# A change to a kernel

A Trainium2 kernel in raw Bass. Each change is traced through the code before it is run; then its result is given, and at the end why.

## The inputs

From the reference program:

~~~python
kernel_name = 'mk_gps_d2_gnn_r16_a4d18e'
~~~

The reference program's inputs, by name, type and shape:

~~~text
x: float32 [3125, 256]
src: int32 [50000]
dst: int32 [50000]
edge_attr_384: float32 [50000, 384]
L0_gnn_Wq: float32 [256, 256]
L0_gnn_bq: float32 [256]
L0_gnn_Wk: float32 [256, 256]
L0_gnn_bk: float32 [256]
L0_gnn_Wv: float32 [256, 256]
L0_gnn_bv: float32 [256]
L0_gnn_Wskip: float32 [256, 256]
L0_gnn_bskip: float32 [256]
L0_gnn_Wgate: float32 [1, 768]
L0_gnn_bgate: float32 [1]
L0_gnn_ln_w: float32 [256]
L0_gnn_ln_b: float32 [256]
L0_gnn_prelu_a: float32 []
L0_mix_Wqkv: float32 [256, 768]
L0_mix_Wproj: float32 [256, 256]
L0_mix_bproj: float32 [256]
L0_mix_ln_g: float32 [256]
L0_mix_ln_b: float32 [256]
L0_mix_Wg1: float32 [256, 64]
L0_mix_bg1: float32 [64]
L0_mix_Wg2: float32 [64, 256]
L0_mix_bg2: float32 [256]
L0_ffn_Wr: float32 [256, 8]
L0_ffn_br: float32 [8]
L0_ffn_W1: float32 [8, 256, 256]
L0_ffn_b1: float32 [8, 256]
L0_ffn_g1: float32 [8, 256]
L0_ffn_be1: float32 [8, 256]
L0_ffn_m1: float32 [8, 256]
L0_ffn_v1: float32 [8, 256]
L0_ffn_W2: float32 [8, 256, 256]
L0_ffn_b2: float32 [8, 256]
L0_ffn_g2: float32 [8, 256]
L0_ffn_be2: float32 [8, 256]
L0_ffn_m2: float32 [8, 256]
L0_ffn_v2: float32 [8, 256]
L0_ffn_Wo: float32 [8, 256, 256]
L0_ffn_bo: float32 [8, 256]
L1_gnn_W_edge: float32 [256, 384]
L1_gnn_b_edge: float32 [256]
L1_gnn_W_node: float32 [256, 256]
L1_gnn_b_node: float32 [256]
L1_gnn_base_weight: float32 [256, 256]
L1_gnn_spline_weight: float32 [256, 256, 7]
L1_gnn_spline_scaler: float32 [256, 256]
L1_mix_w_qkv: float32 [768, 256, 5]
L1_mix_bn_gamma: float32 [768]
L1_mix_bn_beta: float32 [768]
L1_mix_w_dw: float32 [768, 1, 5]
L1_mix_w_pw: float32 [768, 32, 1]
L1_mix_w_res: float32 [256, 512, 1]
L1_mix_b_res: float32 [256]
L1_ffn_W1: float32 [256, 1024]
L1_ffn_b1: float32 [1024]
L1_ffn_Wg: float32 [1024, 8]
L1_ffn_bg: float32 [8]
L1_ffn_Wd: float32 [8, 1024, 256]
L1_ffn_bd: float32 [8, 256]
~~~

## The kernel

This version passes the check below. Parts that the changes do not touch are left out, as marked.

~~~python
from contextlib import ExitStack
import numpy as np
import concourse.bass as bass
from concourse import mybir
from concourse.alu_op_type import AluOpType as ALU
F32 = mybir.dt.float32
I32 = mybir.dt.int32
I16 = mybir.dt.int16
BF16 = mybir.dt.bfloat16
F32R = mybir.dt.float32r
ACT = mybir.ActivationFunctionType
AX = mybir.AxisListType
P = 128
N = 3125
NT = -(-N // P)
NP = NT * P
F = 256
FT = F // P
U = 5
# ... lines 20 to 26 left out
ET = -(-E // P) + G
ET += -ET % ROW_TILES
EP = ET * P
NOWHERE = 1 << 20
SLOTS = 2 * NT - 1
# ... lines 32 to 34 left out
LINE = 1 << LINE_BITS
LINES = 64
# ... lines 37 to 55 left out
MIN_NORM = 1e-15
MAX_NORM = 1.0 - 1e-5
REACH = float(np.arctanh(MAX_NORM))
XQ = 8
HID = 1024
HT = HID // P
MC = 768
MT = MC // P
MG = 2 * MC // 96
class Chain:
    def __init__(self, eng, sem):
        self.eng, self.sem, self.n, self.base = eng, sem, 0, 0
    def __call__(self, ins):
        self.n += 1
        ins.then_inc(self.sem, 1)
        self.eng.wait_ge(self.sem, self.base + self.n)
    def enter(self, i, per):
        self.start, self.base, self.per = self.n, i * per, per
    def leave(self, passes):
        assert self.n - self.start == self.per, (self.n - self.start, self.per)
# ... lines 76 to 82 stand in the diff
        self.ctx.close()
    def sb(self, name, shape, dt=F32):
        return self.ctx.enter_context(self.nc.sbuf_tensor(f"{self.name}_{name}", shape, dt))
# ... lines 86 to 102 stand in the diff
    c(nc.vector.tensor_tensor(work[:], even, odd, ALU.subtract))
    c(nc.vector.tensor_scalar(mv[:, :, 0], mv[:, :, 0], 0.5, None, ALU.mult))
# ... lines 105 to 108 left out
def front(nc, a, m, banks):
    R = ET // ROW_TILES
# ... lines 111 to 113 left out
    with Stage(nc, "front") as st:
# ... lines 115 to 124 left out
        spare = keys[:, NT:SLOTS].rearrange("p t f -> p (t f)")
# ... lines 126 to 134 left out
        block = st.sb("block", [R, 2, G])
# ... lines 136 to 142 left out
        begin = st.sb("begin", [R, 1])
        change = st.sb("change", [R, G], BF16)
        before = st.sb("before", [R, R])
# ... lines 146 to 154 left out
        own, counted, added, begun, listed, worded, steps_kept = (
            st.sem(x) for x in ("own", "counted", "added", "begun", "listed", "worded", "steps_kept"))
# ... lines 157 to 171 left out
        with nc.Block() as whole:
# ... lines 173 to 236 left out
            def _(pe):
# ... lines 238 to 262 left out
                for t in range(NT):
# ... lines 264 to 266 left out
                    if t == COUNT - 1:
# ... lines 268 to 270 left out
                        nc.tensor.matmul(banks[7][0:1, TOTAL_AT:TOTAL_AT + 1], sums[0:R - 1, 0:1], one[0:R - 1], start=True, stop=True).then_inc(added, 1)
# ... lines 272 to 279 left out
            def _(act):
                def root(n):
                    act.wait_ge(var_ready, n + 1)
                    nc.scalar.activation(rstd[:, tiles(n)], mv[:, tiles(n), 1], ACT.Sqrt).then_inc(std_ready, 1)
# ... lines 284 to 309 left out
            def _(dve):
# ... lines 311 to 319 left out
                def normal(n):
                    dve.wait_ge(std_ready, n + 1)
                    c(nc.vector.reciprocal(rstd[:, tiles(n)], rstd[:, tiles(n)]))
                    for t in range(n * U, (n + 1) * U):
                        nc.vector.tensor_scalar(m.rows[:, t], m.x[:, t], mv[:, t, 0:1], rstd[:, t:t + 1], ALU.subtract, ALU.mult).then_inc(rows_ready, 1)
# ... lines 325 to 407 left out
def last_round(eng, m, many=UN):
    at = 3 if many == RING else 1
    return eng.value_load(m.rounds[0:1, at:at + 1], min_val=FEWEST[many] - 1, max_val=STEPS // many - 1)
def rounds_of(eng, m, many=UN):
# ... lines 412 to 417 left out
EARLY_BESIDE_SCANS = (9, 8, 5)
# ... lines 419 to 424 left out
def early_product(nc, m, bank, fill):
    kind, first, last = fill
# ... lines 427 to 434 left out
def early_copy(nc, m, bank, fill):
    kind, first, last = fill
    return nc.scalar.activation(early_rows(m, fill), bank[:, 0:(last - first) * F].rearrange("p (t f n) -> p t f n", f=FT, n=P), ACT.Copy)
def edge_scores(nc, a, m, banks):
    with Stage(nc, "scores") as st:
# ... lines 440 to 445 left out
        spare = m.area[:, 0:UN * G * P + 2 * G * F + G * 2 * F]
# ... lines 447 to 485 left out
        def numbers(u):
# ... lines 487 to 492 left out
        with nc.Block() as block:
# ... lines 494 to 529 left out
            def _(act):
# ... lines 531 to 546 left out
                def raise_keys(n, c):
                    act.wait_ge(shift, 1)
                    at = kT[:, c, bass.ds(n * CH, CH)]
                    nc.scalar.activation(at, at, ACT.Exp, bias=top[:, c:c + 1],
                                         accum_out=totals[:, c, bass.ds(n, 1)]).then_inc(exps, 1)
# ... lines 552 to 625 left out
            def _(pool):
                pool.wait_ge(m.qv_stored[U - 1], 16 * TU)
                with pool.Fori(0, rounds_of(pool, m, RING)) as r:
                    for u in range(RING):
                        pool.wait_ge(index, r * RING + (u + 1))
                        pool.wait_ge(stored[u], r * 16 + 16)
                        pool.sem_inc(gathers, 1)
                        for g in range(u * G, (u + 1) * G):
                            nc.gpsimd.indirect_dma_start(
                                out=qv(u)[:, g - u * G, :], out_offset=None, in_=m.d_qv,
                                in_offset=bass.IndirectOffsetOnAxis(ap=ix[:, g:g + 1], axis=0)
                            ).then_inc(gathered[g], 16)
# ... lines 638 to 954 left out
def largest_scores(nc, a, m, banks):
    TR = ROW_TILES
    R = ET // TR
    ROW = TR * P
    with Stage(nc, "largest") as st:
# ... lines 960 to 972 left out
        loaded, own, rows, scans, turned, done, backs, kept = (
            st.sem(x) for x in ("loaded", "own", "rows", "scans", "turned", "done", "backs", "kept"))
        early_made, early_kept = st.sem("early_made"), st.sem("early_kept")
        def fills(part):
            first = sum(EARLY_BESIDE_SCANS[:part])
            return range(first, first + EARLY_BESIDE_SCANS[part])
        with nc.Block() as block:
            @block.sync
            def _(sp):
                for j, x in enumerate(("dst_scan", "before_scan", "after_scan")):
                    sp.dma_start(dst[:, j], a[x]).then_inc(loaded, 16)
                sp.wait_ge(loaded, 48)
            @block.gpsimd
            def _(pool):
                nc.gpsimd.memset(m.sums[:, 0:NT], 0.0)
                number_windows(nc, m)
            @block.tensor
            def _(pe):
# ... lines 991 to 995 left out
                for h in range(HEADS):
# ... lines 997 to 999 left out
                    tr.then_inc(rows, 1)
# ... lines 1001 to 1017 left out
            def _(act):
                def early(part):
                    for k in fills(part):
                        act.wait_ge(early_made, k + 1)
                        early_copy(nc, m, banks[5 + k % 3], EARLY_TILES[EARLY_IN_SCORES + k]).then_inc(early_kept, 1)
                for part in range(3):
                    early(part)
                for b in range(TR):
                    act.wait_ge(backs, b + 1)
                    nc.scalar.activation(m.probs[:].rearrange("p (r b) h -> p b r h", b=TR)[:, b],
                                         banks[b][:, 0:HEADS * R].rearrange("p (h r) -> p r h", h=HEADS), ACT.Copy)
            @block.vector
            def _(dve):
# ... lines 1031 to 1038 left out
                for h in range(HEADS):
                    dve.wait_ge(rows, h + 1)
# ... lines 1041 to 1068 left out
def unordered_scores(nc, a, m, st, S, wide):
    R, _, ROW = S.shape
    node_of = st.sb("node_of", [P, NT])
    to = st.sb("to", [P, ROW], I32)
# ... lines 1073 to 1079 left out
    named, kept, arrived, used, maxed, stored, own, indexed, taken, gathers = (
        st.sem(x) for x in ("named", "rows_kept", "arrived", "used", "maxed", "stored", "own2", "indexed", "taken", "gathers"))
    gathered = st.gather_sem("gathered")
    rows_begun = st.sem("rows_begun")
    with nc.Block() as block:
        @block.sync
        def _(sp):
            with sp.If(sp.value_load(m.unsorted[0:1, 0:1], min_val=0, max_val=1) > 0):
                sp.dma_start(m.d_rows, S[:].rearrange("r h e -> r (h e)")).then_inc(kept, 16)
                sp.wait_ge(kept, 16)
                with sp.Fori(0, R) as r:
                    sp.wait_ge(used, r + 1)
                    sp.dma_start(row.rearrange("p h e -> p (h e)"),
                                 m.d_rows[bass.ds(r, 1), :].to_broadcast([P, HEADS * ROW])).then_inc(arrived, 16)
                    sp.dma_start(to[:], a["dst_scan"][bass.ds(r, 1), :].to_broadcast([P, ROW])).then_inc(arrived, 16)
                sp.wait_ge(maxed, 1)
                sp.dma_start(m.d_best.rearrange("(t p) h -> p t h", p=P), best[:]).then_inc(stored, 16)
                sp.wait_ge(stored, 16)
        @block.gpsimd
        def _(pool):
            nc.gpsimd.iota(node_of[:], [[P, NT]], base=0, channel_multiplier=1,
                           allow_small_or_imprecise_dtypes=True).then_inc(named, 1)
            with pool.If(pool.value_load(m.unsorted[0:1, 0:1], min_val=0, max_val=1) > 0):
                pool.wait_ge(stored, 16)
                with pool.Fori(0, ET) as j:
                    pool.wait_ge(taken, j + 1)
                    pool.sem_inc(gathers, 1)
                    nc.gpsimd.tensor_copy(ix[:], index[:, bass.ds(j, 1)]).then_inc(indexed, 1)
                    pool.wait_ge(indexed, j + 1)
                    pool.sem_inc(gathers, 1)
                    nc.gpsimd.indirect_dma_start(out=got[:], out_offset=None, in_=m.d_best,
                                                 in_offset=bass.IndirectOffsetOnAxis(ap=ix[:], axis=0)).then_inc(gathered, 16)
        @block.vector
        def _(dve):
            with dve.If(dve.value_load(m.unsorted[0:1, 0:1], min_val=0, max_val=1) > 0):
# ... lines 1115 to 1119 left out
                dve.sem_inc(used, 1)
                with dve.Fori(0, R) as r:
# ... lines 1122 to 1137 left out
                    dve.sem_inc(used, 1)
# ... lines 1139 to 1150 left out
    for at, to in ((slice(0, half), slice(1, NT)), (slice(half, P), slice(0, NT - 1))):
        whole = m.sums[at, to, 0:wide]
        nc.vector.tensor_tensor(whole, whole, m.sums[at, NT:SLOTS, 0:wide], ALU.add)
def attention_sums(nc, a, m, banks):
    WIDE = F + HEADS
    with Stage(nc, "attend") as st:
# ... lines 1157 to 1166 left out
        with nc.Block() as block:
            @block.sync
            def _(sp):
                for j, x in enumerate(("gnn_bskip", "gnn_ln_w", "gnn_ln_b", "mix_bproj")):
                    sp.dma_start(m.vec[:, j], a[x]).then_inc(vec_loaded, 16)
                sp.dma_start(m.vec[:, 4:7], a["gnn_wgate"]).then_inc(vec_loaded, 16)
                sp.dma_start(m.vec[:, 7], a["gnn1_bnode"]).then_inc(vec_loaded, 16)
                sp.dma_start(m.bgate[:], a["gnn_bgate"]).then_inc(vec_loaded, 16)
                sp.dma_start(m.slope[:], a["gnn_slope"]).then_inc(vec_loaded, 16)
                sp.dma_start(m.first, m.d_steps[:, 0:2 * UN * AHEAD_STEPS]).then_inc(vec_loaded, 16)
                with sp.Fori(0, rounds_of(sp, m, RING)) as r:
                    for u in range(RING):
                        t, i = step_at(sp, m, r * RING + u)
# ... lines 1180 to 1185 stand in the diff
                act.sem_inc(multiplied, RING)
                act.wait_ge(diff, 3)
# ... lines 1188 to 1195 left out
                def round_of(r, word, more):
                    for u in range(RING):
                        if more or u + 1 < RING:
                            act.wait_ge(multiplied, r * RING + (u + 2))
                            distance(word, (u + 1) % RING, 0)
                            later = word_at(act, m, r * RING + (u + 2)) if more or u + 2 < RING else word
                            distance(word, (u + 1) % RING, 1)
                            word = later
# ... lines 1204 to 1215 left out
            def _(pool):
                pool.sem_inc(hots, RING)
                pool.sem_inc(weighted, RING)
                pool.sem_inc(kept, RING)
                nc.gpsimd.memset(m.sums[:, NT:SLOTS], 0.0).then_inc(cleared, 1)
                pool.wait_ge(exps, 1)
                with pool.Fori(0, rounds_of(pool, m, RING)) as r:
                    for u in range(RING):
                        s = pool.snap(r * RING + u)
                        t, i = step_at(pool, m, s)
                        pool.wait_ge(multiplied, s + 1)
                        nc.gpsimd.tensor_copy(pv[:, u, :, F:WIDE], m.probs[:, bass.ds(i, G), :]).then_inc(copied, 1)
# ... lines 1228 to 1280 left out
            def _(pe):
                with pe.Fori(0, rounds_of(pe, m, RING)) as r:
                    for u in range(RING):
                        s = pe.snap(r * RING + u)
                        pe.wait_ge(hots, s + (1 + RING))
                        pe.wait_ge(copied, s + 1)
                        pe.wait_ge(weighted, s + (1 + RING))
                        pe.wait_ge(kept, s + 1)
                        for g in range(G):
                            mm = nc.tensor.matmul(banks[u][:, 0:WIDE], hot[:, u, g * P:(g + 1) * P], pv[:, u, g],
                                                  start=g == 0, stop=g == G - 1)
                        mm.then_inc(multiplied, 1)
# ... lines 1293 to 1299 left out
def node_layers(nc, a, m, banks):
# ... lines 1301 to 1305 left out
    with Stage(nc, "nodes") as st:
# ... lines 1307 to 1327 left out
        junk = st.sb("junk", [P, F])
# ... lines 1329 to 1388 left out
        with nc.Block() as block:
            @block.sync
            def _(sp):
# ... lines 1392 to 1410 left out
                for j in range(IN_RING, AHEAD_STEPS):
                    edges_ahead(j)
                    store_ahead(j - IN_RING)
                    if j == IN_RING + 1:
                        for k, x in enumerate(("ffn_w1", "ffn_w2", "ffn_wo")):
# ... lines 1416 to 1418 left out
                for e in range(XQ):
# ... lines 1420 to 1423 left out
                    for k, x in enumerate(("ffn_w1", "ffn_w2", "ffn_wo") if e else ()):
                        sp.dma_start(W[e][:, k], a[x][e]).then_inc(wload[e], 16)
                    if e == 0:
# ... lines 1427 to 1432 stand in the diff
                        sp.dma_start(m.d_h[q * CH:(q + 1) * CH, :].rearrange("(t p) f -> p t f", p=P), h_row(q)).then_inc(h_stored, 16)
                    if q == TU - 2:
# ... lines 1435 to 1437 left out
                        for u in range(UN):
                            i = edge_tile(sp, sp.value_load(m.first[0:1, u:u + 1]))
# ... lines 1440 to 1445 left out
                for k, (_, at, t) in enumerate(pairs(TU - 1)):
# ... lines 1447 to 1465 left out
            def _(pool):
                for p in range(TU):
                    pool.wait_ge(x_back[p], 16)
                    if p:
                        pool.wait_ge(w_ready, p)
                    nc.gpsimd.tensor_tensor(m.x[:, tiles(p)], m.x[:, tiles(p)], bproj.unsqueeze(1).to_broadcast([P, U, F]), ALU.add).then_inc(x_biased, 1)
                    if p:
                        pool.wait_ge(var_a, p)
                        nc.gpsimd.memset(m.sums[:, tiles(p - 1)], 0.0)
                pool.wait_ge(var_a, TU)
                nc.gpsimd.memset(m.sums[:, tiles(TU - 1)], 0.0)
                pool.wait_ge(h_made, TU - 1)
                pool.wait_ge(h_stored, 16 * (TU - 1))
                for made_no in number_windows(nc, m):
                    made_no.then_inc(numbered, 1)
            @block.tensor
            def _(pe):
# ... lines 1483 to 1524 left out
                def turn(rows, sem):
# ... lines 1526 to 1601 left out
            def _(act):
# ... lines 1603 to 1627 left out
                for c, p, x, q in rounds():
                    for e in range(XQ):
                        if c < 0 and e in kept_before:
                            keep_ahead(*kept_before[e])
                            if e == 4:
                                act.wait_ge(std_bn, 1)
                                nc.scalar.activation(sc[:], sc[:], ACT.Sqrt).then_inc(std_bn, 1)
# ... lines 1635 to 1645 left out
                        if e == 0 and q is not None:
                            act.wait_ge(var_c, q + 1)
                            nc.scalar.activation(rstd[:, 2], mv[:, 2, :, 1], ACT.Sqrt).then_inc(std_c, 1)
# ... lines 1649 to 1651 left out
                        if e == 2 and p is not None:
                            act.wait_ge(var_a, p + 1)
                            nc.scalar.activation(rstd[:, 0], mv[:, 0, :, 1], ACT.Sqrt).then_inc(std_a, 1)
# ... lines 1655 to 1673 left out
            def _(dve):
# ... lines 1675 to 1706 left out
                for c, p, x, q in rounds():
                    for e in range(XQ):
                        if e == 0:
# ... lines 1710 to 1726 left out
                            if p is not None:
# ... lines 1728 to 1733 left out
                                for u in range(U):
                                    c_(nc.vector.scalar_tensor_tensor(junk[:], res[:, u], 1.0, gate_res, ALU.mult, ALU.mult,
                                                                      accum_out=dots[:, 1, u:u + 1]))
                        if e == 1:
                            if p is not None:
# ... lines 1739 to 1742 left out
                                for u in range(U):
                                    c_(nc.vector.scalar_tensor_tensor(junk[:], skip[:, u], 1.0, gate_skip, ALU.mult, ALU.mult,
                                                                      accum_out=dots[:, 0, u:u + 1]))
# ... lines 1746 to 1853 left out
def edge_convolution(nc, a, m, banks):
    with Stage(nc, "conv") as st:
# ... lines 1856 to 1865 left out
        later, gathers, free = st.sem("later"), st.sem("gathers"), st.sem("free")
# ... lines 1867 to 1872 left out
        with nc.Block() as block:
            @block.sync
            def _(sp):
                for u in range(UN):
                    sp.sem_inc(arrived[u], 16)
                for to, x in ((m.base_w, "base_w"), (m.spline_w, "spline_w"), (m.scaler, "spline_scaler"), (m.ball_w, "ball_w")):
                    sp.dma_start(to, a[x]).then_inc(later, 16)
# ... lines 1880 to 1893 left out
                    for u in range(UN):
                        edges_in(r * 2 + 2, u)
# ... lines 1896 to 1901 stand in the diff
                def sources(r, u):
                    t, i = step_at(act, m, r * UN + u)
# ... lines 1904 to 1933 left out
            def _(pool):
                with pool.Fori(0, rounds_of(pool, m)) as r:
                    for u in range(UN):
                        pool.wait_ge(index, r * UN + (u + 1))
                        pool.sem_inc(gathers, 1)
                        for g in range(G):
                            nc.gpsimd.indirect_dma_start(
                                out=h[:, u, g, :], out_offset=None, in_=m.d_h,
                                in_offset=bass.IndirectOffsetOnAxis(ap=ix[:, u * G + g:u * G + g + 1], axis=0)
                            ).then_inc(gathered[u * G + g], 16)
# ... lines 1944 to 2028 left out
def spline_layer(nc, a, m, banks):
# ... lines 2030 to 2032 left out
    with Stage(nc, "spline") as st:
# ... lines 2034 to 2043 left out
        assert NC - 2 == 2 * (TU - 1)
# ... lines 2045 to 2048 left out
        norm, f1, f2, small, poly = (st.sb(x, [P, NT]) for x in ("norm", "f1", "f2", "small", "poly"))
        turned, copied, own, own_act, wides, squares, nears, bases, made, added, knots = (
            st.sem(x) for x in ("turned", "copied", "own", "own_act", "wides", "squares", "nears", "bases", "made", "added", "knots"))
# ... lines 2052 to 2056 left out
        with nc.Block() as block:
            @block.sync
            def _(sp):
# ... lines 2060 to 2065 stand in the diff
            def _(pe):
                def turn(t):
# ... lines 2068 to 2073 left out
                def products(t):
                    pe.wait_ge(bases, t + 1)
                    if t >= 2:
                        pe.wait_ge(added, t - 1)
# ... lines 2078 to 2115 left out
            def _(act):
                act.wait_ge(norms, 1)
                nc.scalar.activation(norm[:], norm[:], ACT.Sqrt).then_inc(norms, 1)
# ... lines 2119 to 2132 left out
                def back(t):
# ... lines 2134 to 2140 left out
                    nc.scalar.activation(spl[:, u], wide[:, t % 2], ACT.Square).then_inc(squares, 1)
# ... lines 2142 to 2165 left out
            def _(dve):
# ... lines 2167 to 2169 left out
                nc.vector.tensor_scalar(norm[:], norm[:], float(F), 0.0, ALU.mult, ALU.max).then_inc(norms, 1)
# ... lines 2171 to 2193 left out
                def scale(t):
                    nc.vector.tensor_scalar(m.rows[:, t], m.rows[:, t], f1[:, t:t + 1], None, ALU.mult).then_inc(scaled, 1)
# ... lines 2196 to 2208 left out
                def add(t):
                    dve.wait_ge(made, t + 1)
                    nc.vector.tensor_tensor(m.x[:, t], m.x[:, t], banks[2 + t % 2][:, 0:F], ALU.add).then_inc(added, 1)
# ... lines 2212 to 2229 left out
def ball_attention(nc, a, m, banks):
    WC = 2 * MC
# ... lines 2232 to 2234 left out
    with Stage(nc, "ball") as st:
# ... lines 2236 to 2239 left out
        norm = m.ball_norm
        junk = st.sb("junk", [P, WC])
# ... lines 2242 to 2249 left out
        def h_columns(k, i, begin, end):
            if i == 0:
                return m.last_hT[:, k, begin:end]
            return far_hT[:, k, (i - 1) * CH + begin:(i - 1) * CH + end]
# ... lines 2254 to 2257 left out
        oT = st.sb("oT", [P, 2, OC])
        spare = m.xT[:].rearrange("p f n -> p (f n)")
# ... lines 2260 to 2265 stand in the diff
        var_in, var_out, tables = (st.sem(x) for x in ("var_in", "var_out", "tables"))
        h_back = [st.sem(f"h_back{ch}") for ch in range(TU)]
        (relued, wide_made, squared, rooted, factors, z_made, keyed, prepared, summed, o_made, o_sq, o_turned, o_copied, resed, kept) = (
            st.sem(x) for x in ("relued", "wide_made", "squared", "rooted", "factors", "z_made", "keyed", "prepared", "summed",
                                "o_made", "o_sq", "o_turned", "o_copied", "resed", "kept"))
        def groups(x):
            return x.rearrange("p (g x) -> p g x", g=MG)
        with nc.Block() as block:
            @block.sync
            def _(sp):
# ... lines 2276 to 2282 left out
                sp.dma_start(m.ball_bres[:], a["ball_bres"]).then_inc(top_loaded, 16)
                for to, x in ((m.top_w1[:], "top_w1"), (m.top_b1[:], "top_b1"), (m.top_bg[:], "top_bg"),
                              (m.turn_wg[:, :, P:P + XQ], "top_wg")):
                    sp.dma_start(to, a[x]).then_inc(top_loaded, 16)
# ... lines 2287 to 2289 left out
                sp.wait_ge(top_loaded, 16 * 5)
# ... lines 2291 to 2293 left out
            def _(act):
                act.wait_ge(var_in, 1)
                nc.scalar.activation(sc[:], sc[:], ACT.Sqrt).then_inc(var_out, 1)
                act.wait_ge(tables, 1)
                def relu(i, k, begin=0, end=CH):
                    if i:
                        act.wait_ge(h_back[i], 16)
                    cols = h_columns(k, i, begin, end)
                    nc.scalar.activation(cols, cols, ACT.Relu, scale=sc[:, k:k + 1], bias=bi[:, k:k + 1]).then_inc(relued, 1)
                def length(t):
                    act.wait_ge(wide_made, t + 1)
                    nc.scalar.activation(junk[:], m.psum[:, t % 2 * WC:(t % 2 + 1) * WC], ACT.Square,
                                         accum_out=sq[:, t:t + 1]).then_inc(squared, 1)
                    act.wait_ge(squared, t + 1)
                    nc.scalar.activation(sq[:, t:t + 1], sq[:, t:t + 1], ACT.Sqrt).then_inc(rooted, 1)
# ... lines 2309 to 2315 left out
                def output(t):
                    act.wait_ge(o_made, t + 1)
                    if t:
# ... lines 2319 to 2328 stand in the diff
                length(0)
                scale(0)
                for k in range(REST):
                    relu(0, k, 2 * P, CH)
                length(1)
# ... lines 2334 to 2339 stand in the diff
                        length(t + 2)
                    ch, u = divmod(t, U)
                    if ch + 1 < TU and u < 3:
# ... lines 2343 to 2350 stand in the diff
                    nc.gpsimd.tensor_copy(m.turn_wg[:, k, 0:P], m.ident[:])
                for t in range(NT):
                    u = t % 2
                    qk, v = groups(z[:, u])[:, :, 0:64], groups(z[:, u])[:, :, 64:96]
                    pool.wait_ge(z_made, t + 1)
                    if t >= 2:
                        pool.wait_ge(o_made, t - 1)
                    nc.gpsimd.tensor_scalar(groups(safe[:, u]), v, MIN_NORM, None, ALU.add).then_inc(keyed, 1)
                    nc.gpsimd.tensor_scalar(pair[:, u], qk, 0.0, None, ALU.max).then_inc(keyed, 1)
                    pool.wait_ge(keyed, 2 * t + 2)
                    nc.gpsimd.tensor_tensor(pair[:, u, :, 0:32], pair[:, u, :, 0:32], v, ALU.mult).then_inc(prepared, 1)
            @block.vector
            def _(dve):
# ... lines 2364 to 2384 left out
                def reach(t):
# ... lines 2386 to 2389 left out
                    nc.vector.tensor_scalar(factor[:, at], factor[:, at], REACH, 1.0, ALU.mult, ALU.min).then_inc(factors, 1)
                def keep(t):
                    dve.wait_ge(resed, t + 1)
                    nc.vector.tensor_copy(m.rows[:, tile_at(t)], banks[7][:, 0:F]).then_inc(kept, 1)
                reach(0)
                reach(1)
                for t in range(NT):
                    u = t % 2
                    dve.wait_ge(keyed, 2 * t + 1)
                    c(nc.vector.reciprocal(safe[:, u], safe[:, u]))
# ... lines 2400 to 2406 left out
                    if t >= 3:
                        dve.wait_ge(o_sq, t - 2)
                        dve.wait_ge(o_turned, t - 2)
# ... lines 2410 to 2416 stand in the diff
                pe.wait_ge(widened, 1)
                def widen(t):
# ... lines 2419 to 2453 left out
def top_expert(nc, a, m, banks):
    CH = U * P
    SLOTS = (NP + XQ * (P - 1)) // P
# ... lines 2457 to 2464 left out
    with Stage(nc, "top") as st:
# ... lines 2466 to 2486 left out
        rows = m.rows[:].rearrange("p t f -> p (t f)")
        spare = m.xT[:].rearrange("p f n -> p (f n)")
        in_column = spare[:, 0:NP].rearrange("p (t b) -> p t b", b=P)
        in_tile = spare[:, NP:NP + 2 * NT * SLOTS].rearrange("p (t k s) -> p t k s", k=2, s=SLOTS)
# ... lines 2491 to 2496 stand in the diff
        own, hid, gelu, zs, exps, chosen, counted, placed, named, made = (
            st.sem(x) for x in ("own", "hid", "gelu", "zs", "exps", "chosen", "counted", "placed", "named", "made"))
        experts, turned, staged, summed, x_stored = (st.sem(x) for x in ("experts", "turned", "staged", "summed", "x_stored"))
        added, far_sq, far, floored, tanhed, x_made, var, std, rows_ready, turned_rows, copied_rows = (
            st.sem(x) for x in ("added", "far_sq", "far", "floored", "tanhed", "x_made", "var", "std", "rows_ready",
# ... lines 2502 to 2505 left out
        with nc.Block() as block:
# ... lines 2507 to 2525 left out
            def _(pool):
                nc.gpsimd.memset(ones[:], 1.0).then_inc(made, 1)
                pool.wait_ge(made, 1)
                nc.gpsimd.affine_select(out=before[:], in_=ones[:], compare_op=ALU.is_gt, fill=0.0,
                                        base=0, pattern=[[1, P]], channel_multiplier=-1).then_inc(made, 1)
                nc.gpsimd.iota(order[:], [[0, NT], [-1, XQ]], base=XQ, channel_multiplier=0,
                               allow_small_or_imprecise_dtypes=True).then_inc(made, 1)
                nc.gpsimd.iota(tile_no[:], [[1, SLOTS], [0, XQ]], base=0, channel_multiplier=0,
                               allow_small_or_imprecise_dtypes=True).then_inc(made, 1)
                nc.gpsimd.iota(column[:], [[1, P]], base=0, channel_multiplier=0,
                               allow_small_or_imprecise_dtypes=True).then_inc(made, 1)
                nc.gpsimd.iota(person[:], [[P, NT]], base=-NOBODY, channel_multiplier=1,
                               allow_small_or_imprecise_dtypes=True).then_inc(made, 1)
            @block.tensor
            def _(pe):
# ... lines 2541 to 2547 left out
                def first(ch):
# ... lines 2549 to 2587 left out
            def _(act):
                def lengths(ch):
                    for t in range(ch * U, (ch + 1) * U):
                        act.wait_ge(added, t + 1)
                        if t:
                            act.wait_ge(far_sq, t)
                        nc.scalar.activation(junk[:], m.rows[:, t], ACT.Square, accum_out=f1[:, t:t + 1]).then_inc(far_sq, 1)
                    act.wait_ge(far_sq, (ch + 1) * U)
                    nc.scalar.activation(f1[:, tiles_of(ch)], f1[:, tiles_of(ch)], ACT.Sqrt).then_inc(far, 1)
# ... lines 2597 to 2599 left out
                def root(ch):
# ... lines 2601 to 2603 left out
                    nc.scalar.activation(rstd[:, ch % 2], mv[:, :, 1], ACT.Sqrt).then_inc(std, 1)
# ... lines 2605 to 2611 left out
                def units(ch, begin, end):
                    if ch and begin == 0:
                        act.wait_ge(turned, ch * U * len(GROUPS))
                    for n in range(begin, end):
                        k, hf = divmod(n, 2)
# ... lines 2617 to 2623 stand in the diff
                    keep_rows(u)
                lengths(1)
                for ch in range(TU):
# ... lines 2627 to 2636 left out
                    if ch + 2 < TU:
                        lengths(ch + 2)
# ... lines 2639 to 2641 left out
            def _(dve):
                c = Chain(dve, own)
                norm = m.ball_norm
                def add(ch):
                    for t in range(ch * U, (ch + 1) * U):
                        nc.vector.scalar_tensor_tensor(m.rows[:, t], m.rows[:, t], norm[:, t:t + 1], m.ball_bres[:],
                                                       ALU.mult, ALU.add).then_inc(added, 1)
                def floor(ch):
                    dve.wait_ge(far, ch + 1)
                    nc.vector.tensor_scalar(f1[:, tiles_of(ch)], f1[:, tiles_of(ch)], MIN_NORM, None, ALU.max).then_inc(floored, 1)
                def result(ch):
# ... lines 2653 to 2656 left out
                    for t in range(ch * U, (ch + 1) * U):
                        nc.vector.scalar_tensor_tensor(m.x[:, t], m.rows[:, t], f1[:, t:t + 1], m.x[:, t], ALU.mult, ALU.add).then_inc(x_made, 1)
# ... lines 2659 to 2666 left out
                def normal(ch):
                    dve.wait_ge(std, ch + 1)
                    c(nc.vector.reciprocal(rstd[:, ch % 2], rstd[:, ch % 2]))
                    for u in range(U):
                        t = ch * U + u
                        nc.vector.tensor_scalar(m.rows[:, t], m.x[:, t], mv[:, u, 0:1], rstd[:, ch % 2, u:u + 1],
                                                ALU.subtract, ALU.mult).then_inc(rows_ready, 1)
                def stage(ch, u):
# ... lines 2675 to 2678 left out
                    for g, (k0, k1) in enumerate(GROUPS):
                        dve.wait_ge(turned, t * len(GROUPS) + g + 1)
                        nc.vector.tensor_copy(wide[:, u, k0:k1].rearrange("p k n -> p (k n)"),
                                              banks[5 + g][:, 0:(k1 - k0) * EACH]).then_inc(staged, 1)
                def logits(ch, u):
# ... lines 2684 to 2697 stand in the diff
                        result(ch + 1)
                        normal(ch + 1)
# ... lines 2700 to 2764 left out
            def _(pool):
                def scatter(j):
                    pool.wait_ge(done, j + 1)
                    nc.gpsimd.indirect_dma_start(out=m.out, out_offset=bass.IndirectOffsetOnAxis(ap=who[:, j:j + 1], axis=0),
                                                 in_=y[:, j % U], in_offset=None, bounds_check=N - 1,
                                                 oob_is_err=False).then_inc(scattered[j % U], 16)
                for j in range(SLOTS):
                    if j >= U:
                        scatter(j - U)
                    nc.gpsimd.indirect_dma_start(out=ring(j), out_offset=None, in_=d_hidden,
                                                 in_offset=bass.IndirectOffsetOnAxis(ap=who[:, j:j + 1], axis=0)).then_inc(gathered[j % U], 16)
                for j in range(SLOTS - U, SLOTS):
                    scatter(j)
                for u in range(U):
                    pool.wait_ge(scattered[u], 16 * ((SLOTS - u - 1) // U + 1))
# ... lines 2780 to 2805 left out
            def _(act):
                for j in range(SLOTS):
                    for q in range(2):
                        act.wait_ge(turned2, 2 * j + q + 1)
                        if j >= U:
                            act.wait_ge(y_made, j - U + 1)
                        nc.scalar.activation(hS[:, j % U * HID + q * HALF:j % U * HID + (q + 1) * HALF], banks[j % 2 * 2 + q][:, 0:HALF],
                                             ACT.Copy).then_inc(copied, 1)
            @block.vector
            def _(dve):
                for j in range(SLOTS):
                    e = dve.value_load(expert[0:1, j:j + 1], min_val=0, max_val=XQ - 1)
                    dve.wait_ge(y_made, j + 1)
                    if j >= U:
                        dve.wait_ge(scattered[j % U], 16 * (j // U))
                    nc.vector.tensor_tensor(y[:, j % U].unsqueeze(1), banks[4 + j % 4][:, 0:F].unsqueeze(1), bd[:, bass.ds(e, 1), :],
                                            ALU.add).then_inc(own2, 1)
                    dve.wait_ge(own2, j + 1)
                    nc.vector.scalar_tensor_tensor(y[:, j % U], y[:, j % U], share[:, j:j + 1], ring(j)[:, HID:WIDE],
                                                   ALU.mult, ALU.add).then_inc(done, 1)
class Memory:
    pass
def network(nc, a, out):
    ctx = ExitStack()
    with ctx:
        m = Memory()
        def sb(name, shape, dt=F32):
            return ctx.enter_context(nc.sbuf_tensor(name, shape, dt))
# ... lines 2834 to 2839 left out
        m.rows = sb("rows", [P, NT, F])
# ... lines 2841 to 2843 left out
        edge_ctx = ctx.enter_context(ExitStack())
        m.sums = edge_ctx.enter_context(nc.sbuf_tensor("sums", [P, SLOTS, F + HEADS], F32))
        step_ctx = edge_ctx.enter_context(ExitStack())
        area, m.node, m.src, m.dst, m.rounds, m.unsorted = (
            step_ctx.enter_context(nc.sbuf_tensor(name, shape, dt)) for name, shape, dt in (
# ... lines 2849 to 2852 left out
        m.ids = m.area[:, 0:NP].bitcast(I16)[:, 0:SLOTS * P].rearrange("p (t n) -> p t n", n=P)
        m.steps = m.area[0:1, NP:NP + STEPS].bitcast(I32)
# ... lines 2855 to 2860 stand in the diff
        m.twice = step_ctx.enter_context(nc.sbuf_tensor("twice", [P, NT], F32))
        GH = F // 4
        vec_ctx = ctx.enter_context(ExitStack())
        m.vec, m.bgate, m.slope = (vec_ctx.enter_context(nc.sbuf_tensor(name, shape, F32)) for name, shape in (
            ("vec", [P, 8, F]), ("bgate", [P, 1]), ("slope", [P, 1])))
        mix_ctx = ctx.enter_context(ExitStack())
        m.wqT, m.wg1, both, m.bg1, m.bg2, m.mix_ln = (
            mix_ctx.enter_context(nc.sbuf_tensor(name, shape, F32)) for name, shape in (
# ... lines 2869 to 2871 left out
        m.first = m.wg1[0:1].rearrange("p f n -> p (f n)").bitcast(I32)[:, 0:2 * UN * AHEAD_STEPS]
        assert 2 * UN * AHEAD_STEPS <= FT * GH
# ... lines 2874 to 2876 left out
        line_ctx = ctx.enter_context(ExitStack())
# ... lines 2878 to 2886 left out
        assert EC * F + F <= expert and UN * G * EC * P == 2 * expert and UN == 4
# ... lines 2888 to 2895 left out
        m.qv_stored = [ctx.enter_context(nc.semaphore(f"qv_stored{u}")) for u in range(U)]
        front(nc, a, m, banks)
        with nc.sbuf_tensor("scores", [P, HEADS, ET], F32) as m.scores:
            edge_scores(nc, a, m, banks)
            with nc.sbuf_tensor("probs", [P, ET, HEADS], F32) as m.probs:
# ... lines 2901 to 2916 stand in the diff
        ball_attention(nc, a, m, banks)
        top_expert(nc, a, m, banks)
# ... lines 2919 to 2926 left out
def _layouts(i):
# ... lines 2928 to 2933 left out
    end = np.full(1, -1, np.int32)
# ... lines 2935 to 2939 left out
    far = np.concatenate([dst, np.full(((LINES + 1) * LINE - ET) * P, NOWHERE, np.int32)])
# ... lines 2941 to 2992 left out
~~~

## The check

Each version is built for the chip and then run in the instruction-level simulator with its race detector on. The run must end, and the outputs must be finite and agree with the reference within bounds. A version can fail by a data race, a semaphore race, a deadlock, NaN or inf, wrong values, a read of memory that it has not written, or a refusal by the build. The simulator fills memory that was never written with NaN and refuses most reads of bytes that still belong to an earlier tile.

## Change 1, to the kernel above

~~~diff
--- before.py
+++ after.py
@@ -76,7 +76,7 @@
         self.n, self.base = self.start + self.per * passes, 0
 class Stage:
     def __init__(self, nc, name):
-        self.nc, self.name, self.ctx = nc, name, ExitStack()
+        self.nc, self.name, self.ctx, self.numbers = nc, name, ExitStack(), set()
     def __enter__(self):
         return self
     def __exit__(self, *a):
@@ -86,17 +86,16 @@
     def gather_sem(self, name):
         return self.nc.alloc_semaphore(f"{self.name}_{name}")
     def sem(self, name):
-        return self.ctx.enter_context(self.nc.semaphore(f"{self.name}_{name}"))
-def recycle_semaphores(nc):
-    used = sorted(nc.released_uncleared_semaphores)
-    with nc.Block() as block:
-        @block.sync
-        def _(sp):
-            start = used[0]
-            for i, n in enumerate(used):
-                if i + 1 == len(used) or used[i + 1] != n + 1:
-                    sp.sem_clear(range(start, n + 1))
-                    start = used[i + 1] if i + 1 < len(used) else None
+        s = self.ctx.enter_context(self.nc.semaphore(f"{self.name}_{name}"))
+        self.numbers.add(s.num)
+        return s
+def clear_semaphores(nc, eng, st):
+    used = sorted(set(nc.released_uncleared_semaphores) - st.numbers)
+    start = used[0]
+    for i, n in enumerate(used):
+        if i + 1 == len(used) or used[i + 1] != n + 1:
+            eng.sem_clear(range(start, n + 1))
+            start = used[i + 1] if i + 1 < len(used) else None
 def mean_and_variance(nc, c, stats, mv, work):
     even, odd = stats[:, :, 1], stats[:, :, 4]
     c(nc.vector.tensor_tensor(mv[:, :, 0], even, odd, ALU.add))
@@ -1180,6 +1179,7 @@
                         sp.wait_ge(weighted, r * RING + (u + 1))
                         sp.sem_inc(free, 1)
                         sp.dma_start(v[:, u], m.d_v[u % UN][:, bass.ds(i, G), :]).then_inc(arrived[u], 16)
+                clear_semaphores(nc, sp, st)
                 sp.wait_ge(vec_loaded, 16 * 9)
             @block.scalar
             def _(act):
@@ -1427,6 +1427,7 @@
                         sp.wait_ge(ahead_made, AHEAD_STEPS)
                         sp.dma_start(near_bo[:], a["ffn_bo_near"]).then_inc(bo_loaded, 16)
                         sp.dma_start(far_bo, a["ffn_bo_far"]).then_inc(bo_loaded, 16)
+                clear_semaphores(nc, sp, st)
                 for q in range(TU):
                     if q < TU - 1:
                         sp.wait_ge(h_kept, q + 1)
@@ -1896,6 +1897,7 @@
                 with sp.Fori(2 * AHEAD_STEPS + 1, rounds_of(sp, m)) as r:
                     for u in range(UN):
                         edges_in(r, u)
+                clear_semaphores(nc, sp, st)
                 sp.wait_ge(later, 64)
             @block.scalar
             def _(act):
@@ -2060,6 +2062,7 @@
                 for n in range(NC - 2):
                     sp.wait_ge(h_kept, MT * (n + 1))
                     sp.dma_start(m.d_t[:, :, n * CW:(n + 1) * CW], hst[:, n % 2]).then_inc(stored[n % 2], 16)
+                clear_semaphores(nc, sp, st)
                 for u in range(2):
                     sp.wait_ge(stored[u], 16 * (NC // 2 - 1))
             @block.tensor
@@ -2260,6 +2263,8 @@
         z = spare[:, 0:2 * WC].rearrange("p (u c) -> p u c", u=2)
         safe = spare[:, 2 * WC:2 * WC + 2 * OC].rearrange("p (u c) -> p u c", u=2)
         pair = spare[:, 2 * WC + 2 * OC:2 * WC + 6 * OC].rearrange("p (u g x) -> p u g x", u=2, g=MG)
+        far = m.far_lengths[:, 0:U]
+        first_rooted, first_added, first_squared = (st.sem(x) for x in ("first_rooted", "first_added", "first_squared"))
         loaded, own = st.sem("loaded"), st.sem("own")
         top_loaded, wres_loaded, widened = st.sem("top_loaded"), st.sem("wres_loaded"), st.sem("widened")
         mix_loaded, rest_relued = st.sem("mix_loaded"), st.sem("rest_relued")
@@ -2319,10 +2324,18 @@
                         act.wait_ge(o_sq, t)
                     at = tile_at(t)
                     nc.scalar.activation(junk2[:], out[:, t % 3], ACT.Square, accum_out=norm[:, at:at + 1]).then_inc(o_sq, 1)
+                    if t == NT - 1:
+                        first_lengths(0, 2)
                     act.wait_ge(o_turned, t + 1)
                     if t >= 2:
                         act.wait_ge(resed, t - 1)
                     nc.scalar.activation(oT[:, t % 2], banks[6][:, 0:OC], ACT.Copy).then_inc(o_copied, 1)
+                def first_lengths(begin, end):
+                    for t in range(begin, end):
+                        act.wait_ge(first_added, t + 1)
+                        if t:
+                            act.wait_ge(first_squared, t)
+                        nc.scalar.activation(junk[:, 0:F], m.rows[:, t], ACT.Square, accum_out=far[:, t:t + 1]).then_inc(first_squared, 1)
                 for t in range(2):
                     for k in range(MT):
                         relu(0, k, t * P, (t + 1) * P)
@@ -2334,6 +2347,9 @@
                 for t in range(NT):
                     if t + 1 < NT:
                         scale(t + 1)
+                    if t == NT - 1:
+                        act.wait_ge(o_sq, 2 * U)
+                        nc.scalar.activation(norm[:, 0:U], norm[:, 0:U], ACT.Sqrt).then_inc(first_rooted, 1)
                     if t:
                         output(t - 1)
                     if t + 2 < NT:
@@ -2343,8 +2359,11 @@
                         relu(ch + 1, 2 * u)
                         relu(ch + 1, 2 * u + 1)
                 output(NT - 1)
+                first_lengths(2, U)
+                act.wait_ge(first_squared, U)
+                nc.scalar.activation(far, far, ACT.Sqrt)
                 act.wait_ge(o_sq, NT)
-                nc.scalar.activation(norm[:], norm[:], ACT.Sqrt)
+                nc.scalar.activation(norm[:, U:], norm[:, U:], ACT.Sqrt)
             @block.gpsimd
             def _(pool):
                 for k in range(HT):
@@ -2410,7 +2429,19 @@
                     nc.vector.tensor_tensor(groups(out[:, t % 3]), pair[:, u, :, 0:32], groups(safe[:, u]), ALU.mult).then_inc(o_made, 1)
                     if t + 2 < NT:
                         reach(t + 2)
+                def first_add(begin, end):
+                    for t in range(begin, end):
+                        nc.vector.scalar_tensor_tensor(m.rows[:, t], m.rows[:, t], norm[:, t:t + 1], m.ball_bres[:],
+                                                       ALU.mult, ALU.add).then_inc(first_added, 1)
+                first = norm[:, 0:U]
+                dve.wait_ge(first_rooted, 1)
+                dve.wait_ge(top_loaded, 16 * 5)
+                c(nc.vector.tensor_scalar(first, first, MIN_NORM, None, ALU.max))
+                c(nc.vector.reciprocal(first, first))
+                c(nc.vector.tensor_scalar(first, first, REACH, 1.0, ALU.mult, ALU.min))
+                first_add(0, 1)
                 keep(NT - 2)
+                first_add(1, U)
                 keep(NT - 1)
             @block.tensor
             def _(pe):
@@ -2491,6 +2522,7 @@
         KEPT = NP + 2 * NT * SLOTS
         p, order, sel, seen = (spare[:, KEPT + i * NT * XQ:KEPT + (i + 1) * NT * XQ].rearrange("p (t e) -> p t e", e=XQ) for i in range(4))
         before, ones, column, junk = (spare[:, KEPT + 4 * NT * XQ + i * P:KEPT + 4 * NT * XQ + (i + (1 if i < 3 else FT)) * P] for i in range(4))
+        assert KEPT + 4 * NT * XQ + 5 * P == m.far_at
         f1, f2, slot_tile, slot_column = (spare[:, KEPT + 4 * NT * XQ + 5 * P + i * NT:KEPT + 4 * NT * XQ + 5 * P + (i + 1) * NT] for i in range(4))
         y = wide[:].rearrange("p u k n -> p (u k n)")[:, 0:U * F].rearrange("p (u f) -> p u f", u=U)
         cols = spare[:, 0:2 * FT * CH].rearrange("p (c f n) -> p c f n", c=2, f=FT)
@@ -2617,7 +2649,8 @@
                         act.wait_ge(hid, ch * UNITS + n + 1)
                         nc.scalar.activation(hT[:, k, hf * CW:(hf + 1) * CW], banks[n % BANKS][:, 0:CW], ACT.Gelu,
                                              bias=b1[:, k:k + 1]).then_inc(gelu, 1)
-                lengths(0)
+                act.sem_inc(far_sq, U)
+                act.sem_inc(far, 1)
                 bend(0)
                 root(0)
                 for u in range(U):
@@ -2684,14 +2717,15 @@
                     t = ch * U + u
                     dve.wait_ge(staged, (t + 1) * len(GROUPS))
                     nc.vector.tensor_reduce(z[:, t], wide[:, u, :, P:EACH].rearrange("p k e -> p e k"), AX.X, ALU.add).then_inc(summed, 1)
-                c(nc.vector.tensor_scalar(norm[:], norm[:], MIN_NORM, None, ALU.max))
-                c(nc.vector.reciprocal(norm[:], norm[:]))
-                c(nc.vector.tensor_scalar(norm[:], norm[:], REACH, 1.0, ALU.mult, ALU.min))
-                add(0)
-                add(1)
                 floor(0)
+                dve.sem_inc(added, U)
+                later = norm[:, U:]
+                c(nc.vector.tensor_scalar(later, later, MIN_NORM, None, ALU.max))
+                c(nc.vector.reciprocal(later, later))
+                c(nc.vector.tensor_scalar(later, later, REACH, 1.0, ALU.mult, ALU.min))
                 result(0)
                 normal(0)
+                add(1)
                 for ch in range(TU):
                     if ch + 1 < TU:
                         floor(ch + 1)
@@ -2855,6 +2889,8 @@
         m.last_hT = m.rows[:].rearrange("p t f -> p (t f)")[:, 0:MT * U * P].rearrange("p (k n) -> p k n", k=MT)
         m.mixed = m.rows[:].rearrange("p t f -> p (t f)").rearrange("p (c f n) -> p c f n", c=TU, f=FT)
         spare = m.xT[:].rearrange("p f n -> p (f n)")
+        m.far_at = 2 * MC * 4 + 96
+        m.far_lengths = spare[:, m.far_at:m.far_at + NT]
         m.base_w, m.scaler = (spare[:, k * FT * F:(k + 1) * FT * F].rearrange("p (f n) -> p f n", f=FT) for k in range(2))
         m.spline_w = spare[:, 2 * FT * F:(2 + KS) * FT * F].rearrange("p (f k n) -> p f k n", f=FT, k=KS)
         m.ball_w = spare[:, (2 + KS) * FT * F:(2 + KS) * FT * F + FT * MC].rearrange("p (f n) -> p f n", f=FT)
@@ -2901,16 +2937,13 @@
                 largest_scores(nc, a, m, banks)
                 attention_sums(nc, a, m, banks)
         line_ctx.close()
-        recycle_semaphores(nc)
         node_layers(nc, a, m, banks)
         mix_ctx.close()
         vec_ctx.close()
-        recycle_semaphores(nc)
         edge_convolution(nc, a, m, banks)
         spline_layer(nc, a, m, banks)
         step_ctx.close()
         edge_ctx.close()
-        recycle_semaphores(nc)
         m.ball_norm, m.ball_bres, m.top_w1, m.top_b1, m.top_bg, m.turn_wg = (sb(name, shape) for name, shape in (
             ("ball_norm", [P, NT]), ("ball_bres", [P, F]), ("top_w1", [P, FT, HID]), ("top_b1", [P, HT]), ("top_bg", [P, XQ]),
             ("turn_wg", [P, HT, P + XQ])))
~~~

### Trace

1. Hunks in order.
- `Stage` gains `numbers`; `sem` records `s.num`; `gather_sem` is unchanged.
- `recycle_semaphores` (own Block) becomes `clear_semaphores(nc, eng, st)`, issued on sync inside attend, nodes, conv and spline; its three calls in `network` go.
- ball: new `far` in `m.far_lengths`, three semaphores, `first_lengths` and two split Sqrts on ACT, `first_add` with three factor ops on DVE.
- top: an assert; `lengths(0)` and `add(0)` become `sem_inc`; `add(1)` moves behind `normal(0)`.
- network: `m.far_at`, `m.far_lengths`.

2. Who can still use a cleared semaphore? In attend, the released ones come from front, scores and largest, whose `Stage` exits follow the ends of their Blocks. Sync issues the clear after its own Fori, in a later Block than every wait on them. The old code cleared the same set one Block later. In nodes the set includes attend's, in conv nodes', in spline conv's: each gets cleared later than it used to be. Semaphores such as `m.qv_stored` are entered in the outer `ctx` and not released. The next allocation of a cleared number is in a following stage, behind the Block's end.

3. Can a live number be in the clear list? The stage's own are subtracted through `st.numbers`. Those from `gather_sem` are not in `numbers`; they come from `alloc_semaphore` and are never released by the context. Only if the builder kept a reallocated number in `released_uncleared_semaphores` could conv's `gathered` be hit. The name says released and uncleared, and the printed lines do not contradict that. This stays a small residual risk. An empty list would break `used[0]`, but every caller follows a stage that releases semaphores.

4. Does the number of semaphores still fit? There are 256 per core, of which some are reserved. Before, front, scores, largest and attend piled up uncleared. Now the piles are attend+nodes, nodes+conv, conv+spline, then spline+ball+top. Ball has about 35 with the three new ones (15 in one tuple, 5 `h_back`), and spline and top tens each. The full total cannot be formed, since declarations are left out, but no pile looks as large as the old one.

5. Bytes of `far`. `m.far_at = 2*768*4 + 96 = 6240`. In top, `NP = 3200`, `SLOTS = (3200 + 8*127)//128 = 32`, so KEPT = 3200 + 1600 = 4800; plus 4*25*8 = 800, plus 640, gives 6240. The assert holds, and `f1` is columns 6240 to 6264 of the 6400 in xT (FT*NP). In ball, WC = 1536, MG = 16 and OC = 512: `z` 0 to 3071, `safe` to 4095, `pair` to 6143. `far` at 6240 to 6244 is clear of all printed views. Top's `junk` ends at 6240 exclusive, and `cols` covers 0 to 2559.

6. Is `norm[:, 0:U]` complete when rooted? `first_rooted` needs `o_sq >= 10`. `h_columns` gives i == 0 to `m.last_hT`, so the last chunk is served first and steps 5 to 9 should be tiles 0 to 4. `tile_at` is left out. The layout supports this: `last_hT` covers 6*5*128 = 3840 floats of rows, tiles 0 to 14, which could not be overwritten by `keep(0)` to tile 0 while other columns of it were still to be read. At loop t = 24 ACT has issued outputs 0 to 22, so the wait for 10 closes. After this Sqrt, outputs 23 and 24 write other columns, and the final Sqrt takes only `norm[:, U:]`. Every column is rooted once.

7. DVE in ball. `first_rooted >= 1`, then `top_loaded >= 80`: `ball_bres` and four others make five DMAs, the full 80, so `ball_bres` has landed. Three chained ops use `c`, each waited on `own`, so `first_add(0, 1)` reads a finished factor. A DVE read-after-write needs a wait according to the Trainium skill (VectorE: DVE Perf Modes). Rows 0 to 4 were written by `keep(5)` to `keep(9)`, long before these chained ops; the engine's queue is strict FIFO and `own` reaching its value marks a later instruction complete. `keep(23)` and `keep(24)` write other tiles.

8. Does ACT hang? At t = 24 it issues `first_rooted`, then `output(23)`, `length` being past its range. In `output(24)`: wait `o_made 25`, square, `first_lengths(0, 2)` waits `first_added` 1 and 2. The first comes from `first_add(0, 1)`. The second needs `keep(23)`, that is `resed >= 24`, that is PE's product of step 23. Its input `oT` was copied in `output(23)`, already issued. It writes bank 7 behind `keep(22)`, which is in the DVE loop. PE's turn of step 24 needs only `o_made 25` and the copy of 23 out of bank 6. Nothing named there needs the copy of step 24, which ACT issues after `first_lengths`. PE's order is left out, but either order of turn(24) and product(23) runs.

9. ACT's `junk[:, 0:F]`: `length` waited on `squared` after its last write, and each `first_lengths` trip with t >= 1 waits `first_squared >= t`. At t = 2 that is 2, set by trips 0 and 1. The Sqrt of `far` waits for 5. Its result is read only in top, behind the Block.

10. Top, ACT: `far_sq` = 5, `far` = 1 at once. `floor(0)` waits `far >= 1` and reads `f1[:, 0:5]`, the same bytes as `far`. `bend(0)` and `root(0)` need `floored`, `result(0)` and similar, all issued by DVE before `add(1)`. `lengths(1)` at t = 5 waits `added >= 6`, `far_sq >= 5`. DVE gives 5 by `sem_inc`, then 6 to 10 in `add(1)`. Both increments of `added` come from DVE in order, those of `far_sq` and `far` from ACT, so no wait can be met by a different engine's increment.

11. Does moving `add(1)` block anything? ACT's `keep_rows` depend on rows made by `normal(0)`, ahead of `add(1)`. `floor(1)` waits `far >= 2`, from `lengths(1)`, after `add(1)` in DVE's order and after `keep_rows` in ACT's. No cycle. `later` is chained before `add(1)`; columns 0 to 4 already hold final factors and are not transformed twice. The removed waits of `add(0)` and `lengths(0)` are covered by the Block boundary between ball and top.

12. Legality: the new operands are SBUF fp32, per-partition scalars are [P, 1], and no PSUM bank gains a user.

13. Weighing: no printed line gives a fault. The riskiest new access is `first_lengths(0, 2)` inside `output(24)`, closed by `first_add(1, U)` needing only `resed 24`. The next risk is the in-stage clear, closed by the preceding Blocks and by `- st.numbers`. The unseen parts are PE's order, `tile_at` and the builder's bookkeeping. The forecast is that it passes.

Verdict before the run: it passes the check (chance of passing: 79 in 100).

### Result

The version failed with a semaphore race.

~~~text
SemaphoreRace: SP (I-15376) clears semaphore 139:conv_gathered5 from 784 to 0 but is not ordered after these increments of it, which may then land after it:
  Pool (I-15846) (incremented it to 784)
~~~

## Trying a fix

SP (I-15376) clears semaphore 139, conv_gathered5, at 784, while Pool (I-15846) raised it to 784 with no order before the clear. Conv's `clear_semaphores(nc, sp, st)` is the likely clear: sync's code is emitted before Pool's gathers, which fits the two instruction numbers. It subtracts only `st.numbers`, and `gather_sem` returns `alloc_semaphore` without recording it. So the builder's set likely keeps a reallocated number, the case step 3 left open. The change's move of the clear into the live stage set this off; formerly it followed the Block. The repair here is to exclude every semaphore the stage owns. Recording in `gather_sem` covers all gather semaphores and keeps the in-stage clear; a wait before the clear would still reset a live semaphore.

~~~diff
--- before.py
+++ after.py
@@ -85,5 +85,7 @@
         return self.ctx.enter_context(self.nc.sbuf_tensor(f"{self.name}_{name}", shape, dt))
     def gather_sem(self, name):
-        return self.nc.alloc_semaphore(f"{self.name}_{name}")
+        s = self.nc.alloc_semaphore(f"{self.name}_{name}")
+        self.numbers.add(s.num)
+        return s
     def sem(self, name):
         s = self.ctx.enter_context(self.nc.semaphore(f"{self.name}_{name}"))
~~~

With its number in `st.numbers`, conv_gathered5 drops out of conv's clear list, as do its siblings. Spline may still clear them, but only behind conv's Block, where the gathers have likely been waited on. The risks are another live number allocated in left-out lines, a shorter supply of clean numbers for later stages, and a fault in the ball or top changes that this early stop hid. The first fault should be gone, and a pass is more likely than not. Chance of passing: 80 in 100.

The patched version passed the check.

The run confirms that recording gather numbers removes the reported race and that no second fault shows in the check; the patched version was not run on a chip. It cures the fault and gives up no part of the change. That the builder keeps a reallocated number was a guess, which the pass fits. "formerly it followed the Block" is loose: the old clears ran before conv and again after spline, none between them.

## Why change 1 failed

The rule that decides the case comes from the message: a clear must be ordered against the increments of the semaphore that it resets, since one without an order may land after the clear. Conv's sync leaves its `Fori` and clears with no printed wait on `gathered`. The number was in the clear list because `gather_sem` did not record it in the set that `clear_semaphores` subtracts.

A chip would likely be harmed too (not run). DMA completions arrive independently of sync, so a clear can wipe a count that a consumer still awaits and leave it waiting for ever. The consumers' waits are left out.

The passing kernel was protected by `recycle_semaphores`, which cleared in a Block of its own between stages.

The trace in hindsight. Step 3 went wrong. It noticed that gather semaphores "are not in `numbers`" and named conv's `gathered`, then left the case as a small risk: "The name says released and uncleared, and the printed lines do not contradict that." It leaned on allocation removing a number from the set.

The printed code spoke against this. `- st.numbers` would be pointless if numbers in live use were never in the set, and that reason covers `gather_sem` equally.

Step 13 then called the clear "closed by the preceding Blocks and by `- st.numbers`", although step 3 had shown that the subtraction misses these semaphores.

Step 2 is also false where it says that the old code cleared "the same set one Block later": the old call after attend cleared attend's semaphores too. Its "each gets cleared later than it used to be" holds for attend's, now cleared inside nodes, and for those of nodes, now cleared inside conv. It is false for conv's, which were cleared after spline and are now cleared earlier, inside spline. Step 2 also says that the next allocation of a cleared number is in a following stage. The message shows a cleared number that conv itself had already taken and was using.

Step 4 leaves out a pile. Attend's semaphores are allocated before the clear inside attend is issued, so front, scores, largest and attend still pile up as before, and "no pile looks as large as the old one" is false.

To carry over. When a bulk semaphore clear moves from its own Block into a stage that is running, check for every allocator that its live numbers are excluded. An exclusion set that covers one allocator suggests that the other's numbers can be in the list too.
